# A change to a kernel

A Trainium2 kernel in raw Bass. Each change is traced through the code before it is run; then its result is given, and at the end why.

## The inputs

The reference program's inputs, by name, type and shape:

~~~text
L0_attn_x: float32 [1, 2048, 256]
L0_attn_W_qkv: float32 [256, 768]
L0_attn_W_o: float32 [256, 256]
L0_ffn_w_gate_up: float32 [2048, 256]
L0_ffn_w_proj: float32 [256, 1024]
L1_attn_Wq: float32 [256, 256]
L1_attn_bq: float32 [256]
L1_attn_Wk: float32 [256, 256]
L1_attn_bk: float32 [256]
L1_attn_Wv: float32 [256, 256]
L1_attn_bv: float32 [256]
L1_attn_Wo: float32 [256, 256]
L1_attn_bo: float32 [256]
L1_ffn_w_gate: float32 [256, 1024]
L1_ffn_w_up: float32 [256, 1024]
L1_ffn_w_down: float32 [1024, 256]
~~~

## The kernel

This version passes the check below. Parts that the changes do not touch are left out, as marked.

~~~python
from collections import namedtuple
from contextlib import ExitStack
import numpy as np
import concourse.bass as bass
from concourse import mybir
F32 = mybir.dt.float32
F32R = mybir.dt.float32r
BF16 = mybir.dt.bfloat16
ALU = mybir.AluOpType
ACT = mybir.ActivationFunctionType
AX = mybir.AxisListType
P = 128
TOK = 2048
D = 256
NT = TOK // P
BLK = 512
NB = TOK // BLK
TPB = BLK // P
KD = D // P
HEADS = 16
HD = D // HEADS
HID = 4 * D
NCH = HID // P
GCH = 4
GROUP = 64
HG = 4
NG = HEADS // HG
VW = 32
SROWS = 6 * HD
Q_PARTS = (0, 0, 1, 0, 2, 1)
K_PARTS = (0, 1, 0, 2, 0, 1)
LN_EPS = 1e-5
RMS_EPS = float(np.finfo(np.float32).eps)
NEG = -3.0e38
def ds(a, n):
    return bass.ds(a, n)
def named(g, nc, prefix, names):
    sems = [nc.alloc_semaphore(name=f"{prefix}_{n}") for n in names.split()]
    g.sems += sems
    return namedtuple("Semaphores", names)(*sems)
class Shared:
    pass
def recycle(nc, g):
    nc.all_engine_barrier()
    nc.clear_and_free_semaphores(g.sems)
    nc.all_engine_barrier()
    g.sems = []
def blocks_of(eng, body):
    body(0)
    with eng.Fori(1, NB - 1) as b:
        body(b)
    body(NB - 1)
def is_first(b):
    return isinstance(b, int) and b == 0
def is_last(b):
    return isinstance(b, int) and b == NB - 1
LN_SEMS = "stat aggr var rstd xn tr xhi xlo"
def dve_stats(e, g, s, b):
    for j in range(TPB):
        ins = e.bn_stats(g.stats[:, j, :], g.x[:, ds(b * TPB + j, 1), :].rearrange("p a d -> p (a d)"))
    ins.then_inc(s.stat, 1)
    e.wait_ge(s.stat, b + 1)
    e.tensor_copy(g.fence[:, 0:1], g.stats[:, 0, 0:1])
    for j in range(TPB):
        ins = e.bn_aggr(g.mv[:, j, :], g.stats[:, j, :])
    ins.then_inc(s.aggr, 1)
    e.wait_ge(s.aggr, b + 1)
    e.tensor_scalar(g.var[:, :], g.mv[:, :, 1], LN_EPS, None, ALU.add).then_inc(s.var, 1)
def dve_normalise(e, g, s, b):
    e.wait_ge(s.rstd, b + 1)
    if not is_first(b):
        e.wait_ge(s.tr, b)
    for j in range(TPB):
        ins = e.tensor_scalar(g.xn[:, j, :], g.x[:, ds(b * TPB + j, 1), :].rearrange("p a d -> p (a d)"),
                              g.mv[:, j, 0:1], g.rstd[:, j:j + 1], ALU.subtract, ALU.mult)
    ins.then_inc(s.xn, 1)
def dve_layernorm(e, g, s, b):
    dve_stats(e, g, s, b)
    dve_normalise(e, g, s, b)
def pool_rstd(e, g, s, b):
    e.wait_ge(s.var, b + 1)
    e.tensor_tensor(g.rstd[:, :], g.var[:, :], g.mhalf[:, :], ALU.pow).then_inc(s.rstd, 1)
def pe_transpose(e, g, s, b, src, bank=0):
    for k in range(KD):
        for j in range(TPB):
            ins = e.transpose(g.ps[:, bank + k, j * P:(j + 1) * P], src(j, k), g.ident[:, :])
    ins.then_inc(s.tr, 1)
def act_hi(e, g, s, b, bank=0):
    e.wait_ge(s.tr, b + 1)
    for k in range(KD):
        e.activation(g.xh[:, k, :], g.ps[:, bank + k, :], ACT.Copy).then_inc(s.xhi, 1)
def dve_lo(e, g, s, b, bank=0):
    for k in range(KD):
        e.wait_ge(s.xhi, b * KD + k + 1)
        e.tensor_tensor(g.xl[:, k, :], g.ps[:, bank + k, :], g.xh[:, k, :].bitcast(F32), ALU.subtract).then_inc(s.xlo, 1)
def setup_phase(nc, g, a):
    NW = KD * 2 * HID + NCH * D
    C = 512
    with ExitStack() as ctx:
        s = named(g, nc, "set", "cst xin w wb ab sums sc pos neg wh df done misc")
        raw = ctx.enter_context(nc.sbuf_tensor("set_raw", [P, NW], F32))
        wb = ctx.enter_context(nc.sbuf_tensor("set_wb", [P, NW], BF16))
        ab = ctx.enter_context(nc.sbuf_tensor("set_abs", [P, NW], BF16))
        ones = ctx.enter_context(nc.sbuf_tensor("set_ones", [P, P], BF16))
        sc = ctx.enter_context(nc.sbuf_tensor("set_scale", [P, NW], BF16))
        thr = ctx.enter_context(nc.sbuf_tensor("set_thr", [P, 2, C], F32))
        pos = ctx.enter_context(nc.sbuf_tensor("set_pos", [P, 2, C], BF16))
        neg = ctx.enter_context(nc.sbuf_tensor("set_neg", [P, 2, C], BF16))
        n = NW // C
        block = ctx.enter_context(nc.Block())
        @block.sync
        def _(e):
            e.dma_start(g.cst[:, :], a["consts"]).then_inc(s.cst, 16)
            e.dma_start(raw[:, 0:KD * 2 * HID].rearrange("p (k h) -> p k h", k=KD),
                        a["w_gu"].rearrange("(k p) h -> p k h", p=P)).then_inc(s.w, 16)
            e.dma_start(raw[:, KD * 2 * HID:].rearrange("p (c d) -> p c d", c=NCH),
                        a["w_pj"].rearrange("(c p) d -> p c d", p=P)).then_inc(s.w, 16)
            e.dma_start(g.x[:, :, :], a["x"].rearrange("(t p) d -> p t d", p=P)).then_inc(s.xin, 16)
            e.wait_ge(s.xin, 16)
        @block.gpsimd
        def _(e):
            e.memset(g.mhalf[:, :], -0.5)
            e.memset(g.one_col[:, :], 1.0)
            e.memset(g.one_row[:, :], 1.0).then_inc(s.misc, 1)
            e.wait_ge(s.misc, 1)
        @block.scalar
        def _(e):
            e.wait_ge(s.w, 32)
            for c in range(n):
                e.activation(wb[:, c * C:(c + 1) * C], raw[:, c * C:(c + 1) * C], ACT.Copy).then_inc(s.wb, 1)
                e.wait_ge(s.wb, c + 1)
                e.activation(ab[:, c * C:(c + 1) * C], wb[:, c * C:(c + 1) * C], ACT.Abs).then_inc(s.ab, 1)
        @block.tensor
        def _(e):
            e.wait_ge(s.cst, 17)
            for c in range(n):
                e.wait_ge(s.ab, c + 1)
                if c >= 4:
                    e.wait_ge(s.sc, c - 3)
                e.matmul(g.ps[:, c % 4, :], ones[:, :], ab[:, c * C:(c + 1) * C],
                         start=True, stop=True).then_inc(s.sums, 1)
        @block.vector
        def _(e):
            e.wait_ge(s.cst, 16)
            e.tensor_copy(g.identb[:, :], g.ident[:, :])
            e.tensor_copy(g.later[:, :], g.cst[:, 2 * P + BLK:3 * P + BLK])
            e.tensor_copy(ones[:, :], g.cst[:, P + BLK:2 * P + BLK]).then_inc(s.cst, 1)
            for c in range(n):
                cs = slice(c * C, (c + 1) * C)
                h = c % 2
                e.wait_ge(s.sums, c + 1)
                e.tensor_scalar(sc[:, cs], g.ps[:, c % 4, :], 1.0 / GROUP, 1e-8, ALU.mult, ALU.max).then_inc(s.sc, 1)
                e.wait_ge(s.sc, c + 1)
                e.tensor_scalar(thr[:, h, :], sc[:, cs], 257.0 / 512.0, None, ALU.mult).then_inc(s.pos, 1)
                e.wait_ge(s.pos, 2 * c + 1)
                e.tensor_tensor(pos[:, h, :], ab[:, cs], thr[:, h, :], ALU.is_gt).then_inc(s.pos, 1)
                e.wait_ge(s.pos, 2 * c + 2)
                e.tensor_tensor(pos[:, h, :], pos[:, h, :], sc[:, cs], ALU.mult).then_inc(s.neg, 1)
                e.tensor_scalar(neg[:, h, :], wb[:, cs], 0.0, 2.0, ALU.is_gt, ALU.mult).then_inc(s.neg, 1)
                e.wait_ge(s.neg, 2 * c + 2)
                e.scalar_tensor_tensor(out=neg[:, h, :], in0=neg[:, h, :], scalar=-1.0, in1=pos[:, h, :],
                                       op0=ALU.add, op1=ALU.mult).then_inc(s.wh, 1)
                e.wait_ge(s.wh, c + 1)
                e.tensor_tensor(pos[:, h, :], neg[:, h, :], wb[:, cs], ALU.subtract).then_inc(s.df, 1)
                e.wait_ge(s.df, c + 1)
                e.tensor_tensor(g.wt[:, cs], wb[:, cs], pos[:, h, :], ALU.add).then_inc(s.done, 1)
            e.wait_ge(s.done, n)
def split_phase(nc, g, name, loads, small=()):
    with ExitStack() as ctx:
        s = named(g, nc, name, "w hi lo sm")
        widths = [int(np.prod(dims)) for _, dims, _, _ in loads]
        raw = ctx.enter_context(nc.sbuf_tensor(f"{name}_raw", [P, sum(widths)], F32))
        C = 1024
        block = ctx.enter_context(nc.Block())
        offs = np.cumsum([0] + widths)
        def pieces():
            for i, w in enumerate(widths):
                for c in range(0, w, C):
                    yield i, c, min(C, w - c)
        @block.sync
        def _(e):
            for i, (dram, dims, _, _) in enumerate(loads):
                e.dma_start(raw[:, offs[i]:offs[i + 1]].rearrange("p (k n) -> p k n", k=dims[0]), dram).then_inc(s.w, 16)
            for dst, src in small:
                e.dma_start(dst, src).then_inc(s.sm, 16)
            if small:
                e.wait_ge(s.sm, 16 * len(small))
        @block.scalar
        def _(e):
            e.wait_ge(s.w, 16 * len(loads))
            for i, c, m in pieces():
                e.activation(loads[i][2][:, c:c + m], raw[:, offs[i] + c:offs[i] + c + m], ACT.Copy).then_inc(s.hi, 1)
        @block.vector
        def _(e):
            for q, (i, c, m) in enumerate(pieces()):
                e.wait_ge(s.hi, q + 1)
                ins = e.tensor_tensor(loads[i][3][:, c:c + m], raw[:, offs[i] + c:offs[i] + c + m],
                                      loads[i][2][:, c:c + m].bitcast(F32), ALU.subtract)
                ins.then_inc(s.lo, 1)
            e.wait_ge(s.lo, q + 1)
def ffn_phase(nc, g, name, ternary, out=None):
    names = LN_SEMS + " gu silu mul hhi hlo dnh dn res"
    names += " sq sqc sqs ms inv" if ternary else " abs cmp sum rank keep"
    names += " out" if out is not None else ""
    with ExitStack() as ctx:
        s = named(g, nc, name, names)
        def sb(n, shape, dt):
            return ctx.enter_context(nc.sbuf_tensor(f"{name}_{n}", shape, dt))
        g.xh, g.xl = sb("xh", [P, KD, BLK], F32R), sb("xl", [P, KD, BLK], F32R)
        g.xn = sb("xn", [P, TPB, D], F32)
        h32 = sb("h", [P, 2, GCH, BLK], F32)
        hh, hl = sb("hh", [P, 2, GCH, BLK], F32R), sb("hl", [P, 2, GCH, BLK], F32R)
        sil = sb("silu", [P, 2, BLK], F32)
        if ternary:
            sq = sb("sq", [P, 2, BLK], F32)
            ssq = sb("ssq", [P, 2, BLK], F32)
            ms, inv = sb("ms", [P, TPB], F32), sb("inv", [P, TPB], F32)
            w_up = [g.wt[:, 0:KD * 2 * HID].rearrange("p (k h) -> p k h", k=KD)]
            w_dn = [g.wt[:, KD * 2 * HID:].rearrange("p (c d) -> p c d", c=NCH)]
            terms = [(0, 0), (0, 1)]
            hs = h32
            slots, TB = (0, 2, 0, 2, 0, 2, 0, 2), 4
        else:
            ab = sb("abs", [P, 2, GCH, BLK], F32)
            win = sb("win", [P, 6, BLK], BF16)
            rank = sb("rank", [P, GCH, BLK], BF16)
            w_up = [t[:, :].rearrange("p (k h) -> p k h", k=KD) for t in (g.wgu_h, g.wgu_l)]
            w_dn = [t[:, :].rearrange("p (c d) -> p c d", c=NCH) for t in (g.wdn_h, g.wdn_l)]
            terms = [(0, 0), (0, 1), (1, 0)]
            hs = ab
            slots, TB = (0, 2, 4, 0, 2, 4, 0, 4), 2
        xp, hp = [g.xh, g.xl], [hh, hl]
        block = ctx.enter_context(nc.Block())
        @block.tensor
        def _(e):
            def gate_up(b, c):
                n = b * NCH + c
                if ternary:
                    if not (is_first(b) and c < 2):
                        e.wait_ge(s.mul, n - 1)
                elif not (is_first(b) and c < 3) and c != 1:
                    e.wait_ge(s.mul, n - 1 if c in (0, NCH - 1) else n - 2)
                for half in range(2):
                    col = half * HID + c * P
                    for k in range(KD):
                        if c == 0 and half == 0:
                            e.wait_ge(s.xlo, b * KD + k + 1)
                        for q, (w, x) in enumerate(terms):
                            ins = e.matmul(g.ps[:, slots[c] + half, :], w_up[w][:, k, col:col + P], xp[x][:, k, :],
                                           start=k == 0 and q == 0, stop=k == KD - 1 and q == len(terms) - 1)
                ins.then_inc(s.gu, 1)
            def down(b, u):
                e.wait_ge(s.hlo, b * NCH + u * GCH + GCH)
                if u == 0 and not is_first(b):
                    e.wait_ge(s.res, b)
                for j in range(TPB):
                    todo = [(i, w, x) for i in range(GCH) for w, x in terms]
                    for q, (i, w, x) in enumerate(todo):
                        ins = e.matmul(g.ps[:, 6 + j // 2, (j % 2) * D:(j % 2 + 1) * D], hp[x][:, u, i, j * P:(j + 1) * P],
                                       w_dn[w][:, u * GCH + i, :], start=u == 0 and q == 0 and j % 2 == 0,
                                       stop=u == 1 and q == len(todo) - 1, skip_group_check=True)
                ins.then_inc(s.dn if u else s.dnh, 1)
            def squares(b):
                e.wait_ge(s.sqc, b * NCH + NCH)
                for j in range(TPB):
                    for u in range(2):
                        ins = e.matmul(g.ps[:, 4, j:j + 1], ssq[:, u, j * P:(j + 1) * P], g.one_col[:, :],
                                       start=j == 0 and u == 0, stop=u == 1, skip_group_check=True)
                ins.then_inc(s.sqs, 1)
            def transposes(b):
                e.wait_ge(s.xn, b + 1)
                if not is_first(b):
                    if ternary and not (isinstance(b, int) and b == 1):
                        e.wait_ge(s.ms, b - 1)
                    if not ternary:
                        e.wait_ge(s.mul, b * NCH - 3)
                pe_transpose(e, g, s, b, lambda j, k: g.xn[:, j, k * P:(k + 1) * P], TB)
            def body(b):
                for c in range(NCH):
                    gate_up(b, c)
                    if ternary:
                        if c == 2 and not is_first(b):
                            squares(b - 1)
                            down(b - 1, 1)
                        if c == NCH - 1:
                            down(b, 0)
                    elif not is_first(b):
                        if c == 2:
                            down(b - 1, 0)
                        if c == 5:
                            down(b - 1, 1)
                    if c == NCH - 2 and not is_last(b):
                        transposes(b + 1)
            transposes(0)
            blocks_of(e, body)
            if ternary:
                squares(NB - 1)
            else:
                down(NB - 1, 0)
            down(NB - 1, 1)
        @block.scalar
        def _(e):
            def silu(b, c):
                n = b * NCH + c
                e.wait_ge(s.gu, n + 1)
                if not (is_first(b) and c < 2):
                    e.wait_ge(s.mul, n - 1)
                e.activation(sil[:, c % 2, :], g.ps[:, slots[c], :], ACT.Silu).then_inc(s.silu, 1)
            def hi(b, c):
                if not ternary:
                    e.wait_ge(s.keep, b * NCH + c + 1)
                if not is_first(b):
                    e.wait_ge(s.dn if c >= GCH else s.dnh, b)
                e.activation(hh[:, c // GCH, c % GCH, :], hs[:, c // GCH, c % GCH, :], ACT.Copy).then_inc(s.hhi, 1)
            def side(b, c):
                n = b * NCH + c
                e.wait_ge(s.mul, n + 1)
                if ternary:
                    hi(b, c)
                    if not (is_first(b) and c < 2):
                        e.wait_ge(s.sqc, n - 1)
                    e.activation(sq[:, c % 2, :], h32[:, c // GCH, c % GCH, :], ACT.Square).then_inc(s.sq, 1)
                else:
                    if not is_first(b):
                        e.wait_ge(s.hlo, n - NCH + 1)
                    e.activation(ab[:, c // GCH, c % GCH, :], h32[:, c // GCH, c % GCH, :], ACT.Abs).then_inc(s.abs, 1)
            def body(b):
                for c in range(NCH):
                    if c == NCH - 1 and not is_last(b):
                        e.wait_ge(s.gu, b * NCH + NCH)
                        act_hi(e, g, s, b + 1, TB)
                    silu(b, c)
                    if c:
                        side(b, c - 1)
                    elif not is_first(b):
                        side(b - 1, NCH - 1)
                    if not ternary and c == GCH - 1 and not is_first(b):
                        for i in range(GCH):
                            hi(b - 1, GCH + i)
                    if not ternary and c == NCH - 1:
                        for i in range(GCH):
                            hi(b, i)
            act_hi(e, g, s, 0, TB)
            blocks_of(e, body)
            side(NB - 1, NCH - 1)
            if not ternary:
                for i in range(GCH):
                    hi(NB - 1, GCH + i)
        @block.vector
        def _(e):
            def multiply(b, c):
                n = b * NCH + c
                e.wait_ge(s.silu, n + 1)
                if not is_first(b):
                    e.wait_ge(s.sq if ternary else s.abs, n - NCH + 1)
                e.tensor_tensor(h32[:, c // GCH, c % GCH, :], sil[:, c % 2, :], g.ps[:, slots[c] + 1, :],
                                ALU.mult).then_inc(s.mul, 1)
            def lo(b, c):
                e.wait_ge(s.hhi, b * NCH + c + 1)
                e.tensor_tensor(hl[:, c // GCH, c % GCH, :], h32[:, c // GCH, c % GCH, :],
                                hh[:, c // GCH, c % GCH, :].bitcast(F32), ALU.subtract).then_inc(s.hlo, 1)
            PAIRS = [(0, 1), (0, 2), (0, 3), (1, 2), (1, 3), (2, 3)]
            def choose(b, u, i):
                un = b * 2 + u
                if i == 0:
                    e.wait_ge(s.abs, b * NCH + u * GCH + GCH)
                if i < 2:
                    for q in range(3 * i, 3 * i + 3):
                        ins = e.tensor_tensor(win[:, q, :], ab[:, u, PAIRS[q][0], :], ab[:, u, PAIRS[q][1], :], ALU.is_ge)
                    ins.then_inc(s.cmp, 1)
                elif i == 2:
                    e.wait_ge(s.cmp, 2 * un + 2)
                    e.tensor_tensor(rank[:, 0, :], win[:, 0, :], win[:, 1, :], ALU.add)
                    e.tensor_tensor(rank[:, 1, :], win[:, 3, :], win[:, 4, :], ALU.add)
                    e.tensor_tensor(rank[:, 2, :], win[:, 5, :], win[:, 1, :], ALU.subtract)
                    e.tensor_tensor(rank[:, 3, :], win[:, 2, :], win[:, 4, :], ALU.add).then_inc(s.sum, 1)
                else:
                    e.wait_ge(s.sum, un + 1)
                    e.tensor_tensor(rank[:, 0, :], rank[:, 0, :], win[:, 2, :], ALU.add)
                    e.tensor_tensor(rank[:, 1, :], rank[:, 1, :], win[:, 0, :], ALU.subtract)
                    e.tensor_tensor(rank[:, 2, :], rank[:, 2, :], win[:, 3, :], ALU.subtract)
                    e.tensor_tensor(rank[:, 3, :], rank[:, 3, :], win[:, 5, :], ALU.add).then_inc(s.rank, 1)
                    e.wait_ge(s.rank, un + 1)
                    for m, (bound, op) in enumerate([(1.5, ALU.is_gt), (0.5, ALU.is_gt), (-0.5, ALU.is_gt), (1.5, ALU.is_lt)]):
                        e.scalar_tensor_tensor(out=ab[:, u, m, :], in0=rank[:, m, :], scalar=bound, in1=h32[:, u, m, :],
                                               op0=op, op1=ALU.mult).then_inc(s.keep, 1)
            def mean_squares(b):
                e.wait_ge(s.sqs, b + 1)
                e.tensor_scalar(ms[:, :], g.ps[:, 4, 0:TPB], 4.0 / HID, 4.0 * RMS_EPS, ALU.mult, ALU.add).then_inc(s.ms, 1)
            def residual(b):
                if ternary:
                    e.wait_ge(s.inv, b + 1)
                e.wait_ge(s.dn, b + 1)
                for j in range(TPB):
                    xt = g.x[:, ds(b * TPB + j, 1), :].rearrange("p a d -> p (a d)")
                    ins = e.scalar_tensor_tensor(out=xt, in0=g.ps[:, 6 + j // 2, (j % 2) * D:(j % 2 + 1) * D],
                                                 scalar=inv[:, j:j + 1] if ternary else 0.5, in1=xt, op0=ALU.mult, op1=ALU.add)
                ins.then_inc(s.res, 1)
            def body(b):
                for c in range(NCH):
                    if c == NCH - 1 and not is_last(b):
                        dve_lo(e, g, s, b + 1, TB)
                    multiply(b, c)
                    if ternary:
                        if c:
                            lo(b, c - 1)
                        elif not is_first(b):
                            lo(b - 1, NCH - 1)
                        if c == 3 and not is_first(b):
                            mean_squares(b - 1)
                        if c == 6 and not is_first(b):
                            residual(b - 1)
                    elif c >= GCH:
                        choose(b, 0, c - GCH)
                    elif not is_first(b):
                        choose(b - 1, 1, c)
                    if not is_last(b) and c == 1:
                        dve_stats(e, g, s, b + 1)
                    if not is_last(b) and c == 3:
                        dve_normalise(e, g, s, b + 1)
                if not ternary and not is_first(b):
                    residual(b - 1)
            dve_layernorm(e, g, s, 0)
            dve_lo(e, g, s, 0, TB)
            blocks_of(e, body)
            if ternary:
                lo(NB - 1, NCH - 1)
                mean_squares(NB - 1)
            else:
                for i in range(GCH):
                    choose(NB - 1, 1, i)
            residual(NB - 1)
            e.wait_ge(s.res, NB)
        @block.gpsimd
        def _(e):
            def lo(b, c):
                e.wait_ge(s.hhi, b * NCH + c + 1)
                e.tensor_tensor(hl[:, c // GCH, c % GCH, :], hs[:, c // GCH, c % GCH, :],
                                hh[:, c // GCH, c % GCH, :].bitcast(F32), ALU.subtract).then_inc(s.hlo, 1)
            def sum_squares(b, u):
                for i in range(1, GCH):
                    n = b * NCH + u * GCH + i
                    e.wait_ge(s.sq, n + 1)
                    if i == 1:
                        if u == 0 and not is_first(b):
                            e.wait_ge(s.sqs, b)
                        e.tensor_tensor(ssq[:, u, :], sq[:, 0, :], sq[:, 1, :], ALU.add).then_inc(s.sqc, 2)
                    else:
                        e.wait_ge(s.sqc, n)
                        e.tensor_tensor(ssq[:, u, :], ssq[:, u, :], sq[:, i % 2, :], ALU.add).then_inc(s.sqc, 1)
            def inverse(b):
                e.wait_ge(s.ms, b + 1)
                e.tensor_tensor(inv[:, :], ms[:, :], g.mhalf[:, :], ALU.pow).then_inc(s.inv, 1)
            def body(b):
                if not is_last(b):
                    pool_rstd(e, g, s, b + 1)
                if ternary:
                    sum_squares(b, 0)
                    if not is_first(b):
                        inverse(b - 1)
                    sum_squares(b, 1)
                else:
                    if not is_first(b):
                        for i in range(GCH):
                            lo(b - 1, GCH + i)
                    for i in range(GCH):
                        lo(b, i)
            pool_rstd(e, g, s, 0)
            blocks_of(e, body)
            if ternary:
                inverse(NB - 1)
            else:
                for i in range(GCH):
                    lo(NB - 1, GCH + i)
        if out is not None:
            @block.sync
            def _(e):
                for b in range(NB):
                    e.wait_ge(s.res, b + 1)
                    e.dma_start(out.rearrange("(t p) d -> p t d", p=P)[:, b * TPB:(b + 1) * TPB, :],
                                g.x[:, b * TPB:(b + 1) * TPB, :]).then_inc(s.out, 16)
                e.wait_ge(s.out, 16 * NB)
def qkv_phase(nc, g, name, rope, a):
    names = LN_SEMS + " qk p0 r1 p1 p2 v vev vtab vinit cp0 cp1 cp2 cp3 vd kl" + (" za zc tab" if rope else "")
    with ExitStack() as ctx:
        s = named(g, nc, name, names)
        def sb(n, shape, dt):
            return ctx.enter_context(nc.sbuf_tensor(f"{name}_{n}", shape, dt))
        g.xh, g.xl = sb("xh", [P, KD, BLK], F32R), sb("xl", [P, KD, BLK], F32R)
        g.xn = sb("xn", [P, TPB, D], F32)
        NM = 4
        parts = sb("parts", [P, NM, 3, BLK], BF16)
        vst = sb("vst", [P, TPB, HEADS, VW], F32)
        spare = g.y[:, :, :].rearrange("p a c -> p (a c)").rearrange("p (s n) -> p s n", n=BLK)
        z, zb, cs = spare[:, 0:NM, :], spare[:, NM:NM + 2, :], spare[:, NM + 2:NM + 4, :]
        wq = [t[:, :].rearrange("p (k n) -> p k n", k=KD) for t in (g.wqkv_h, g.wqkv_l)]
        xp = [g.xh, g.xl]
        terms = [(0, 0), (0, 1), (1, 0)]
        krows = g.krows
        cp = [s.cp0, s.cp1, s.cp2, s.cp3]
        block = ctx.enter_context(nc.Block())
        @block.tensor
        def _(e):
            def transposes(b):
                e.wait_ge(s.xn, b + 1)
                pe_transpose(e, g, s, b, lambda j, k: g.xn[:, j, k * P:(k + 1) * P])
            def body(b):
                e.wait_ge(s.xlo, b * KD + KD)
                for m in range(NM):
                    if rope and not (is_first(b) and m < 2):
                        e.wait_ge(s.za, 2 * (b * NM + m - 1))
                    if not rope and not is_first(b):
                        e.wait_ge(s.r1, (b - 1) * NM + m + 1)
                    for swapped in range(2 if rope else 1):
                        col = swapped * 3 * D + m * P
                        bank = 2 + 2 * (m % 2) + swapped if rope else 2 + m
                        todo = [(k, w, x) for k in range(KD) for w, x in terms]
                        for q, (k, w, x) in enumerate(todo):
                            ins = e.matmul(g.ps[:, bank, :], wq[w][:, k, col:col + P], xp[x][:, k, :],
                                           start=q == 0, stop=q == len(todo) - 1)
                    ins.then_inc(s.qk, 1)
                if not is_first(b):
                    e.wait_ge(s.vev, 2 * b)
                for j in range(TPB):
                    dst = g.ps[:, 6 + j // 2, (j % 2) * D:(j % 2 + 1) * D]
                    todo = [(k, w, x) for k in range(KD) for w, x in terms]
                    for q, (k, w, x) in enumerate(todo):
                        ins = e.matmul(dst, xp[x][:, k, j * P:(j + 1) * P], wq[w][:, k, 2 * D:3 * D],
                                       start=q == 0, stop=not rope and q == len(todo) - 1)
                    if rope:
                        ins = e.matmul(dst, g.one_row[:, :], g.brow[:, 0:D], start=False, stop=True)
                    if j % 2:
                        ins.then_inc(s.v, 1)
                if not is_last(b):
                    transposes(b + 1)
            transposes(0)
            blocks_of(e, body)
        @block.scalar
        def _(e):
            def second_part(b, m):
                e.wait_ge(s.r1, b * NM + m + 1)
                e.activation(parts[:, m, 1, :], z[:, m, :], ACT.Copy).then_inc(s.p1, 1)
            def body(b):
                for m in range(NM):
                    if m:
                        second_part(b, m - 1)
                    if rope:
                        e.wait_ge(s.zc, b * NM + m + 1)
                    else:
                        e.wait_ge(s.qk, b * NM + m + 1)
                    if not is_first(b):
                        e.wait_ge(cp[m], 16 * b)
                    e.activation(parts[:, m, 0, :], z[:, m, :] if rope else g.ps[:, 2 + m, :], ACT.Copy).then_inc(s.p0, 1)
                second_part(b, NM - 1)
                for v in range(2):
                    e.wait_ge(s.v, b * 2 + v + 1)
                    if v == 0:
                        if is_first(b):
                            e.wait_ge(s.vinit, 1)
                        else:
                            e.wait_ge(s.vd, 16 * b)
                    e.activation(vst[:, 2 * v:2 * v + 2, :, 0:HD],
                                 g.ps[:, 6 + v, :].rearrange("p (j h d) -> p j h d", j=2, d=HD), ACT.Copy).then_inc(s.vev, 1)
                if not is_last(b):
                    act_hi(e, g, s, b + 1)
            act_hi(e, g, s, 0)
            blocks_of(e, body)
        @block.vector
        def _(e):
            def rotate(b, m):
                n = b * NM + m
                slot = 2 + 2 * (m % 2)
                if m == 0:
                    e.wait_ge(s.tab, 32 * b + 32)
                e.wait_ge(s.qk, n + 1)
                e.scalar_tensor_tensor(out=z[:, m, :], in0=g.ps[:, slot, :], scalar=g.bqk[:, m:m + 1], in1=cs[:, 0, :],
                                       op0=ALU.add, op1=ALU.mult).then_inc(s.za, 1)
                if not (is_first(b) and m < 2):
                    e.wait_ge(s.zc, n - 1)
                e.scalar_tensor_tensor(out=zb[:, m % 2, :], in0=g.ps[:, slot + 1, :], scalar=g.bqk[:, NM + m:NM + m + 1],
                                       in1=cs[:, 1, :], op0=ALU.add, op1=ALU.mult).then_inc(s.za, 1)
            def remainder(b, m):
                e.wait_ge(s.p0, b * NM + m + 1)
                e.tensor_tensor(z[:, m, :], z[:, m, :] if rope else g.ps[:, 2 + m, :], parts[:, m, 0, :],
                                ALU.subtract).then_inc(s.r1, 1)
            def body(b):
                for m in range(NM):
                    if not is_first(b):
                        e.wait_ge(s.p2, (b - 1) * NM + m + 1)
                    if rope:
                        rotate(b, m)
                        if m:
                            remainder(b, m - 1)
                    else:
                        remainder(b, m)
                    if not is_last(b) and m == 1:
                        dve_stats(e, g, s, b + 1)
                    if not is_last(b) and m == 2:
                        dve_normalise(e, g, s, b + 1)
                if rope:
                    remainder(b, NM - 1)
                if not is_last(b):
                    dve_lo(e, g, s, b + 1)
            dve_layernorm(e, g, s, 0)
            dve_lo(e, g, s, 0)
            blocks_of(e, body)
        @block.gpsimd
        def _(e):
            e.memset(vst[:, :, :, HD + 1:VW], 0.0)
            e.memset(vst[:, :, :, HD:HD + 1], 1.0).then_inc(s.vinit, 1)
            def third_part(b, m):
                e.wait_ge(s.p1, b * NM + m + 1)
                e.tensor_tensor(parts[:, m, 2, :], z[:, m, :], parts[:, m, 1, :], ALU.subtract).then_inc(s.p2, 1)
            def body(b):
                for m in range(NM):
                    if rope:
                        e.wait_ge(s.za, 2 * (b * NM + m + 1))
                        e.tensor_tensor(z[:, m, :], z[:, m, :], zb[:, m % 2, :], ALU.add).then_inc(s.zc, 1)
                    if m:
                        third_part(b, m - 1)
                    if not is_last(b) and m == 1:
                        pool_rstd(e, g, s, b + 1)
                third_part(b, NM - 1)
            pool_rstd(e, g, s, 0)
            blocks_of(e, body)
        @block.sync
        def _(e):
            def tables(b):
                for t in range(2):
                    e.dma_start(cs[:, t, :], a["rope"][t, :, ds(b * BLK, BLK)]).then_inc(s.tab, 16)
            def load_k(b):
                for c in range(NM // 2, NM):
                    e.wait_ge(cp[c], 16 * b + 16)
                for sec in range(6):
                    e.dma_start(g.kt[sec * HD:(sec + 1) * HD, :, ds(b * BLK, BLK)],
                                a["qk_scratch"][K_PARTS[sec], 1, :, ds(b * BLK, BLK)].rearrange("(h d) t -> d h t", d=HD)).then_inc(s.kl, 16)
            if rope:
                tables(0)
            e.dma_start(g.kt[SROWS:krows, :, :], a["kx"][0:krows - SROWS]).then_inc(s.vtab, 16)
            for b in range(NB):
                for m in range(NM):
                    if rope and m == NM - 1 and b < NB - 1:
                        e.wait_ge(s.za, 2 * NM * (b + 1))
                        tables(b + 1)
                    e.wait_ge(s.p2, b * NM + m + 1)
                    dst = a["qk_scratch"][:, m // 2, m % 2 * P:(m % 2 + 1) * P, b * BLK:(b + 1) * BLK]
                    e.dma_start(dst.rearrange("a p t -> p a t"), parts[:, m, :, :]).then_inc(cp[m], 16)
                    if m == 0 and b:
                        load_k(b - 1)
                e.wait_ge(s.vev, 2 * b + 2)
                e.dma_start(a["v_scratch"][:, b * TPB:(b + 1) * TPB, :],
                            vst[:, :, :, :].rearrange("p j h w -> p j (h w)")).then_inc(s.vd, 16)
            load_k(NB - 1)
            e.wait_ge(s.kl, 96 * NB)
            e.wait_ge(s.vd, 16 * NB)
            e.wait_ge(s.vtab, 16)
            for c in range(NM):
                e.wait_ge(cp[c], 16 * NB)
def attention_phase(nc, g, name, a, qx):
    names = "ql qrest vl0 vl1 vl2 vl3 amm mx cfin cp ct ctc cdma st ex pv ose ot ri y"
    with ExitStack() as ctx:
        s = named(g, nc, name, names)
        def sb(n, shape, dt):
            return ctx.enter_context(nc.sbuf_tensor(f"{name}_{n}", shape, dt))
        krows = g.krows
        xrows = krows - SROWS
        qt = sb("qt", [krows, HEADS, BLK], BF16)
        vg = sb("vg", [P, NT, HG * VW], F32)
        pr = sb("probs", [P, 2, HG, BLK], F32)
        junk = sb("junk", [P, TPB, BLK], BF16)
        mp = sb("maxima", [P, HG * TPB, NB], F32)
        cneg = sb("cneg", [P, HG, TPB], F32)
        crem = sb("crem", [P, HG, TPB], F32)
        crow = sb("crow", [P, TPB, 3 * HG], BF16)
# ... lines 675 to 681 left out
        QLOAD = 7 * 16
        def n_units(qb, hg):
            return sum(NG * TPB * (q + 1) for q in range(qb)) + hg * (TPB * (qb + 1))
        def n_max(qb, hg):
            return sum(NG * HG * TPB * (q + 1) for q in range(qb)) + hg * (HG * TPB * (qb + 1))
        def step(qb, hg):
            return NG * qb + hg
        def very_first(qb, hg):
            return qb == 0 and isinstance(hg, int) and hg == 0
        def steps(eng, body):
            for qb in range(NB):
                later = (qb + 1,) if qb < NB - 1 else (None,)
                if qb:
                    with eng.Fori(0, NG - 2) as hg:
                        body(qb, hg, qb, hg + 1, qb, hg + 2)
                else:
                    body(0, 0, 0, 1, 0, 2)
                    body(0, 1, 0, 2, 0, 3)
                body(qb, NG - 2, qb, NG - 1, later[0], 0)
                body(qb, NG - 1, later[0], 0, later[0], 1)
        def key_tiles(qb):
            return [(TPB * qb + r, r * P) for r in range(TPB)] + [(t, 0) for t in range(TPB * qb)]
        def row_unit(qb):
            return TPB * (qb + 1) - (4 if qb else 3)
        def row_place(qb):
            return 2 + 3 * (row_unit(qb) + 1)
        def early_items(qb):
            return 0 if qb is None else HG * TPB * (qb + 1) // 5
        def max_done(qb, nqb, at):
            if nqb is None:
                return 0
            n, early = HG * TPB * (nqb + 1), early_items(nqb)
            return min(n, early + -(-(n - early) * at // (row_place(qb) - (4 if qb else 2))))
        def max_early(qb, aqb, at):
            places = 3 * TPB * (qb + 1) - row_place(qb)
            return max(0, -(-early_items(aqb) * (at - row_place(qb)) // places))
        def max_items(qb):
            return [(h, t, c) for h in range(HG) for t in range(TPB) for c in range(qb + 1)]
# ... lines 720 to 768 left out
            def maxima_rows(qb, hg):
                e.wait_ge(s.cfin, step(qb, hg) + 1)
                for t in range(TPB):
                    ins = e.transpose(psb[0:3 * HG, t * P:(t + 1) * P], crow[:, t, :], g.identb[:, :])
                ins.then_inc(s.ct, 1)
            def output(st):
                e.wait_ge(s.ose, st)
                for t in range(TPB):
                    ins = e.transpose(ps_o[:, t, :], osb[:, t * P:(t + 1) * P], g.ident[:, :])
                ins.then_inc(s.ot, 1)
# ... lines 779 to 782 left out
                def advance(at):
                    nonlocal done, early
                    for k in range(done, max_done(qb, nqb, at)):
                        max_product(nqb, nhg, k, max_items(nqb)[k])
                        done = k + 1
                    for k in range(early, max_early(qb, aqb, at)):
                        max_product(aqb, ahg, k, max_items(aqb)[k])
                        early = k + 1
# ... lines 791 to 813 left out
        def _(e):
            def maxima(qb, hg, first, end):
                n = n_max(qb, hg)
                for k, (h, t, c) in list(enumerate(max_items(qb)))[first:end]:
                    if c < qb:
                        e.wait_ge(s.amm, n + k + 1 + (c == qb - 1))
                    elif qb == 0:
                        e.wait_ge(s.amm, n + k + 1)
                        e.tensor_copy(g.fence[:, k % 4:k % 4 + 1], g.mhalf[:, 0:1])
                    w = BLK if c < qb else (t + 1) * P
                    src = g.ps[:, 5 + (k + 1) % 3, 0:w]
                    dst = mp[:, h * TPB + t, c:c + 1]
                    if c < qb:
                        e.tensor_reduce(dst, src, AX.X, ALU.max).then_inc(s.mx, 1)
                    else:
                        e.tensor_tensor_reduce(out=junk[:, t, 0:w], in0=src, in1=mask[:, BLK - w:BLK], scale=1.0, scalar=NEG,
                                               op0=ALU.add, op1=ALU.max, accum_out=dst).then_inc(s.mx, 1)
            def finish_maxima(qb, hg):
                e.wait_ge(s.mx, n_max(qb, hg) + HG * TPB * (qb + 1))
                st = step(qb, hg)
                e.tensor_reduce(cneg[:, :, :].rearrange("p h t -> p (h t)"), mp[:, :, 0:qb + 1], AX.X, ALU.max,
                                negate=True).then_inc(s.cp, 1)
                e.wait_ge(s.cp, 4 * st + 1)
                if not very_first(qb, hg):
                    e.wait_ge(s.ct, st)
                cr = crow[:, :, :].rearrange("p t (a h) -> p a h t", a=3)
                e.tensor_copy(cr[:, 0], cneg[:, :, :]).then_inc(s.cp, 1)
                e.wait_ge(s.cp, 4 * st + 2)
                e.tensor_tensor(crem[:, :, :], cneg[:, :, :], cr[:, 0], ALU.subtract).then_inc(s.cp, 1)
                e.wait_ge(s.cp, 4 * st + 3)
                e.tensor_copy(cr[:, 1], crem[:, :, :]).then_inc(s.cp, 1)
                e.wait_ge(s.cp, 4 * st + 4)
                e.tensor_tensor(cr[:, 2], crem[:, :, :], cr[:, 1], ALU.subtract).then_inc(s.cfin, 1)
            def normalise(st):
                e.wait_ge(s.ot, st)
                po = ps_o.rearrange("p t (h w) -> p t h w", h=HG)
                e.reciprocal(rinv[:, :, :], po[:, :, :, HD]).then_inc(s.ri, 1)
                e.wait_ge(s.ri, st)
                yv = g.y[:, ds((st - 1) * TPB, TPB), :].rearrange("p t (h d) -> p t h d", h=HG)
                e.tensor_tensor(yv, po[:, :, :, 0:HD], rinv[:, :, :].unsqueeze(3).broadcast_to([P, TPB, HG, HD]),
                                ALU.mult).then_inc(s.y, 1)
            def body(qb, hg, nqb, nhg, aqb, ahg):
                before = max_done(qb, nqb, 2)
                if nqb is not None:
                    maxima(nqb, nhg, early_items(nqb), before)
                if not very_first(qb, hg):
                    normalise(step(qb, hg))
                if nqb is not None:
                    maxima(nqb, nhg, before, None)
                    finish_maxima(nqb, nhg)
                if aqb is not None:
                    maxima(aqb, ahg, 0, early_items(aqb))
            maxima(0, 0, 0, None)
            finish_maxima(0, 0)
            maxima(0, 1, 0, early_items(0))
            steps(e, body)
            normalise(NG * NB)
            e.wait_ge(s.y, NG * NB)
        @block.scalar
        def _(e):
            def rows(qb, hg):
                st = step(qb, hg)
                e.wait_ge(s.ct, st + 1)
                if not very_first(qb, hg):
                    e.wait_ge(s.cdma, 16 * st)
                e.activation(ctt[:, :], psb[0:3 * HG, 0:BLK], ACT.Copy).then_inc(s.ctc, 1)
            def body(qb, hg, nqb, nhg, aqb, ahg):
                for u, (kt, off) in enumerate(key_tiles(qb)):
                    un = n_units(qb, hg) + u
                    for pair in range(2):
                        e.wait_ge(s.st, 2 * un + pair + 1)
                        if pair == 0 and not (qb == 0 and isinstance(hg, int) and hg == 0 and u < 2):
                            e.wait_ge(s.pv, un - 1)
                        e.activation(pr[:, u % 2, 2 * pair:2 * pair + 2, off:BLK], g.ps[:, 2 * pair:2 * pair + 2, off:BLK],
                                     ACT.Exp, scale=HD ** -0.5).then_inc(s.ex, 1)
                    if u == row_unit(qb) + 1 and nqb is not None:
                        rows(nqb, nhg)
                e.wait_ge(s.pv, n_units(qb, hg) + TPB * (qb + 1))
                if not very_first(qb, hg):
                    e.wait_ge(s.ot, step(qb, hg))
                e.activation(osb[:, :], g.ps[:, 4, :], ACT.Copy).then_inc(s.ose, 1)
            rows(0, 0)
            steps(e, body)
        @block.sync
        def _(e):
            def load_q(qb, hg, n, loaded):
                for sec in range(6):
                    e.dma_start(qt[sec * HD:(sec + 1) * HD, ds(hg, n), :],
                                a["qk_scratch"][Q_PARTS[sec], 0, ds(hg * HD, n * HD), qb * BLK:(qb + 1) * BLK]
                                .rearrange("(h d) t -> d h t", d=HD)).then_inc(loaded, 16)
                e.dma_start(qt[SROWS:krows, ds(hg, n), :], qx[0:xrows, ds(hg, n), qb * BLK:(qb + 1) * BLK]).then_inc(loaded, 16)
            def load_v(j, hg):
                e.dma_start(vg[:, j * TPB:(j + 1) * TPB, :],
                            a["v_scratch"][:, j * TPB:(j + 1) * TPB, ds(hg * HG * VW, HG * VW)]).then_inc(vl[j], 16)
            def rows(qb, hg):
                e.wait_ge(s.ctc, step(qb, hg) + 1)
                e.dma_start(qt[SROWS:SROWS + 3, ds(hg * HG, HG), :], ctt[:, :]).then_inc(s.cdma, 16)
            def body(qb, hg, nqb, nhg):
                st = step(qb, hg)
                if nqb is not None:
                    order = [nqb] + list(range(nqb))
                    for j in order:
                        if j <= qb:
                            used = TPB if j == qb else TPB + TPB * (j + 1)
                            if used == TPB * (qb + 1):
                                rows(nqb, nhg)
                            e.wait_ge(s.pv, n_units(qb, hg) + used)
                        load_v(j, nhg)
                if qb < NB - 1:
                    e.wait_ge(s.st, 2 * n_units(qb, hg) + 2 * TPB * (qb + 1))
                    e.wait_ge(s.ql, QLOAD * (st + 1))
                    if st == 1:
                        e.wait_ge(s.qrest, QLOAD)
                    load_q(qb + 1, hg * HG, HG, s.ql)
            load_v(0, 0)
            load_q(0, 0, HG, s.ql)
            load_q(0, HG, HEADS - HG, s.qrest)
            rows(0, 0)
            for st in range(NB * NG):
                last = st == NB * NG - 1
                body(st // NG, st % NG, None if last else (st + 1) // NG, None if last else (st + 1) % NG)
            e.wait_ge(s.cdma, 16 * NG * NB)
def project_phase(nc, g, name, bias):
    with ExitStack() as ctx:
        s = named(g, nc, name, "tr xhi xlo o res")
        def sb(n, shape, dt):
            return ctx.enter_context(nc.sbuf_tensor(f"{name}_{n}", shape, dt))
# ... lines 941 to 945 left out
        def _(e):
            def transposes(b):
                yv = g.y[:, :, :].rearrange("p (b a t) c -> p b a t c", b=NB, a=NG)
                for a in range(NG):
                    k, r = a // (NG // KD), a % (NG // KD) * HG * HD
                    for j in range(TPB):
                        ins = e.matmul(g.ps[r:r + HG * HD, k, j * P:(j + 1) * P], yv[:, b, a, j, :], g.ident[:, :],
                                       start=True, stop=True)
                ins.then_inc(s.tr, 1)
            for b in range(NB):
                if b:
                    e.wait_ge(s.xlo, b * KD)
                transposes(b)
                e.wait_ge(s.xlo, b * KD + KD)
                if b:
                    e.wait_ge(s.res, b)
                for j in range(TPB):
                    todo = [(k, w, x) for k in range(KD) for w, x in [(0, 0), (0, 1), (1, 0)]]
                    for q, (k, w, x) in enumerate(todo):
                        ins = e.matmul(g.ps[:, 4 + j, 0:D], xp[x][:, k, j * P:(j + 1) * P], wo[w][:, k, :],
                                       start=q == 0, stop=not bias and q == len(todo) - 1)
                    if bias:
                        ins = e.matmul(g.ps[:, 4 + j, 0:D], g.one_row[:, :], g.brow[:, D:2 * D], start=False, stop=True)
                    ins.then_inc(s.o, 1)
        @block.scalar
        def _(e):
            with e.Fori(0, NB) as b:
                act_hi(e, g, s, b)
        @block.vector
        def _(e):
            with e.Fori(0, NB) as b:
                dve_lo(e, g, s, b)
                for j in range(TPB):
                    e.wait_ge(s.o, b * TPB + j + 1)
                    xt = g.x[:, ds(b * TPB + j, 1), :].rearrange("p a d -> p (a d)")
                    ins = e.tensor_tensor(xt, g.ps[:, 4 + j, 0:D], xt, ALU.add)
                ins.then_inc(s.res, 1)
            e.wait_ge(s.res, NB)
def build(nc, a, out):
    with ExitStack() as ctx:
        def sb(n, shape, dt, c=ctx):
            return c.enter_context(nc.sbuf_tensor(n, shape, dt))
        g = Shared()
        g.sems = []
        g.ps = ctx.enter_context(nc.psum_tensor("psum", [P, 8, 512], F32))
# ... lines 991 to 1014 left out
        def kmajor(ap):
            return ap.rearrange("(k p) n -> p k n", p=P)
# ... lines 1017 to 1034 left out
def shape_constants():
# ... lines 1036 to 1064 left out
    rope = np.stack([np.tile(np.cos(angle).T, (P // HD, 1)), np.tile((np.sin(angle) * sign).T, (P // HD, 1))])
    return {"consts": consts, "kx": kx.astype(bf), "qx_alibi": qx.astype(bf), "qx_rope": np.zeros((3, HEADS, TOK), bf),
            "rope": rope.astype(f32)}
def kernel(**inputs):
# ... lines 1069 to 1073 left out
    def members(w):
        return w.reshape(2, P, 4, -1).transpose(0, 2, 1, 3).reshape(HID, -1)
# ... lines 1076 to 1092 left out
    a = {n: nc.dram_tensor(f"in_{n}", v.shape, _mybir.dt.from_np(v.dtype), kind="ExternalInput").ap() for n, v in arrays.items()}
    a["qk_scratch"] = nc.dram_tensor("qk_scratch", (3, 2, D, TOK), BF16, kind="Internal").ap()
    a["v_scratch"] = nc.dram_tensor("v_scratch", (P, NT, HEADS * VW), F32, kind="Internal").ap()
    out = nc.dram_tensor("out_x", (TOK, D), _mybir.dt.float32, kind="ExternalOutput").ap()
# ... lines 1097 to 1100 left out
~~~

## The check

Each version is built for the chip and then run in the instruction-level simulator with its race detector on. The run must end, and the outputs must be finite and agree with the reference within bounds. A version can fail by a data race, a semaphore race, a deadlock, NaN or inf, wrong values, a read of memory that it has not written, or a refusal by the build. The simulator fills memory that was never written with NaN and refuses most reads of bytes that still belong to an earlier tile.

## Change 1, to the kernel above

~~~diff
--- before.py
+++ after.py
@@ -285,9 +285,9 @@
                         if c == NCH - 1:
                             down(b, 0)
                     elif not is_first(b):
-                        if c == 2:
+                        if c == 3:
                             down(b - 1, 0)
-                        if c == 5:
+                        if c == 6:
                             down(b - 1, 1)
                     if c == NCH - 2 and not is_last(b):
                         transposes(b + 1)
@@ -334,25 +334,25 @@
                         side(b, c - 1)
                     elif not is_first(b):
                         side(b - 1, NCH - 1)
-                    if not ternary and c == GCH - 1 and not is_first(b):
+                    if not ternary and c == 0 and not is_first(b):
+                        for i in range(GCH):
+                            hi(b - 1, i)
+                    if not ternary and c == GCH and not is_first(b):
                         for i in range(GCH):
                             hi(b - 1, GCH + i)
-                    if not ternary and c == NCH - 1:
-                        for i in range(GCH):
-                            hi(b, i)
             act_hi(e, g, s, 0, TB)
             blocks_of(e, body)
             side(NB - 1, NCH - 1)
             if not ternary:
-                for i in range(GCH):
-                    hi(NB - 1, GCH + i)
+                for i in range(NCH):
+                    hi(NB - 1, i)
         @block.vector
         def _(e):
             def multiply(b, c):
                 n = b * NCH + c
                 e.wait_ge(s.silu, n + 1)
                 if not is_first(b):
-                    e.wait_ge(s.sq if ternary else s.abs, n - NCH + 1)
+                    e.wait_ge(s.sq if ternary else s.keep, n - NCH + 1)
                 e.tensor_tensor(h32[:, c // GCH, c % GCH, :], sil[:, c % 2, :], g.ps[:, slots[c] + 1, :],
                                 ALU.mult).then_inc(s.mul, 1)
             def lo(b, c):
@@ -416,7 +416,7 @@
                         choose(b - 1, 1, c)
                     if not is_last(b) and c == 1:
                         dve_stats(e, g, s, b + 1)
-                    if not is_last(b) and c == 3:
+                    if not is_last(b) and c == (3 if ternary else 5):
                         dve_normalise(e, g, s, b + 1)
                 if not ternary and not is_first(b):
                     residual(b - 1)
@@ -461,17 +461,15 @@
                     sum_squares(b, 1)
                 else:
                     if not is_first(b):
-                        for i in range(GCH):
-                            lo(b - 1, GCH + i)
-                    for i in range(GCH):
-                        lo(b, i)
+                        for i in range(NCH):
+                            lo(b - 1, i)
             pool_rstd(e, g, s, 0)
             blocks_of(e, body)
             if ternary:
                 inverse(NB - 1)
             else:
-                for i in range(GCH):
-                    lo(NB - 1, GCH + i)
+                for i in range(NCH):
+                    lo(NB - 1, i)
         if out is not None:
             @block.sync
             def _(e):
~~~

### Trace

1. The hunks in order; the changed branches lie on the non-ternary path.
 - PE `body`: `down(b - 1, 0)` moves from c == 2 to 3 and `down(b - 1, 1)` from 5 to 6 (banks 6 and 7; hh, hl; `hlo`, `res`, `dnh`, `dn`).
 - ACT `body`: `hi(b-1, 0..3)` now comes at c == 0 of block b instead of `hi(b, 0..3)` at c == 7. `hi(b-1, 4..7)` moves from c == 3 to 4, and the tail issues all eight (hh, ab; `keep`, `hhi`).
 - DVE `multiply`: the wait on `s.abs` becomes one on `s.keep`, same value (h32).
 - DVE `body`: `dve_normalise(b + 1)` moves from c == 3 to 5 (xn; `rstd`, `tr`, `xn`).
 - Pool `body`: all eight `lo(b - 1, i)` run in block b; the tail runs eight (hl; `hhi`, `hlo`).

2. Counting semaphores. ACT issues `hi` in the order (0,0..3), (0,4..7), (1,0..3) and so on. Blocks 1, 2 and 3 issue those of blocks 0, 1 and 2, and the tail issues block 3, making 32 `hhi` increments. Pool issues `lo` in the same order, 32 times, with waits hhi >= b*8+c+1. For blocks 1 and 2, b is a loop value, so `hi(b-1, ...)` is not "first" and waits dnh or dn >= b-1. At b = 1 that is 0, which is already met. `side(b-1, 7)` at b = 1 waits hlo >= 0. No wait asks for a count that is never reached.

3. Is ab overwritten while `hi` or `lo` still needs the preceding block's values? `side(b, c)` waits `e.wait_ge(s.hlo, n - NCH + 1)`. For b = 1, c = 0 that is hlo >= 1, i.e. `lo(0,0)` done; that operation itself waited for `hhi` 1. So both readers of ab[0,0] have finished. For c = 4 it is hlo >= 5, and for c = 7, issued at c = 0 of block 2, hlo >= 8. Each slot's last reader is covered.

4. Can those abs waits now deadlock, since `hi` comes later? ACT in block 1 runs silu(1,0), side(0,7), hi(0,0..3), silu(1,1), side(1,0), on to silu(1,4), side(1,3), hi(0,4..7), silu(1,5), side(1,4).
 side(1,0) needs hlo 1, whose hi precedes it. side(1,3) needs hlo 4, also preceded. side(1,4) needs hlo 5, and hi(0,4) is at c = 4, before it. The last possible place for each is respected.

5. Is Pool able to reach `lo(0,0)` in time? Pool's block 1 starts with `pool_rstd(2)`, waiting var >= 3, from `dve_stats` at DVE c = 1. DVE must pass multiply(1,0), choose(0,1,0), multiply(1,1) and choose(0,1,1). choose(0,1,0) waits abs >= 8, given by side(0,7) at ACT c = 0. multiply(1,1) waits silu 10; silu(1,1) is issued before side(1,0) and waits mul >= 8, all of block 0. The hi(0,0..3) before it need keep >= 4, from choose(0,0,3) at DVE c = 7 of block 0. So var comes without Pool's lo, and no cycle closes. The last block skips rstd.

6. Does hi(0,4..7) have its keeps? It needs keep 5..8, from choose(0,1,3) at DVE c = 3, after multiply(1,3). That needs silu(1,3), which ACT issued at c = 3. Next, choose(1,0,0) at DVE c = 4 waits abs >= 12, from side(1,3), which ACT issues before hi(0,4..7). That order also holds.

7. The new wait in `multiply`: keep >= n-7. At (1,0) it is keep >= 1, available since the end of block 0. At (1,4), n = 12, it is 5; choose(0,1,3) was issued at c = 3, earlier on DVE's own queue, so DVE does not wait for something behind itself. At (3,7) it is 24, issued at c = 3 of block 3.
 Does dropping `abs` expose ACT's read of h32? A keep of unit u exists only after choose's `e.wait_ge(s.abs, b * NCH + u * GCH + GCH)`, covering four Abs reads of that unit. The new wait covers both the Abs read and the keep's read of h32. `hi` and `lo` use `hs = ab`, not h32, on this path. Covered.

8. PE. In block 1 at c = 3, after gate_up(1,3), down(0,0) waits hlo >= 4. That follows hi(0,0..3) and steps 4 and 5, needing only gate_up(1,0) and (1,1) from PE. At c = 6 down(0,1) waits hlo >= 8, needing hi(0,4..7) at ACT c = 4 and thus gu of (1,4), already issued. In block 3 the same holds with hlo 20 and 24. In the tail, down(3,0) waits hlo >= 28 and res >= 3, and down(3,1) waits hlo >= 32.
 Does residual close a cycle? residual(b-1) ends DVE's body b and waits dn >= b, from PE c = 6; PE does not need that residual until c == 3 of the next block, or the tail, where down(b,0) waits res >= b. At the tail, hi(3,0..3) needs dnh >= 3, hi(3,4..7) needs dn >= 3 and keep 32; DVE runs choose(3,1,·) after residual(2). All reachable.

9. Are hh or hl overwritten while down reads them? hi(1,0..3), in block 2 at c = 0, waits dnh >= 1, which means down(0,0) finished in block 1. hi(1,4..7) waits dn >= 1. Pool's hl write waits on the matching hhi, so it follows the same down. Down's banks 6 and 7 get one `start` per bank at u == 0; u == 1 comes next with nothing between in those banks. The Trainium skill says a first matmul clears written bits for its bank by quadrants. j = 0 and j = 2 start before their bank neighbours, so the groups remain intact.

10. The normalise move. At DVE c = 5 of block b it waits rstd >= b+2 (Pool's first act in block b) and tr >= b+1 (the previous reading of xn). PE's transposes at c = 6 wait xn >= b+2 and mul >= 8b+5, the latter releasing banks 2 and 3 after chunk 4. Does DVE c = 5 need PE c = 6? multiply(b,5) needs gu(b,5), which precedes; choose(b,0,1) needs nothing more. PE then proceeds to gate_up(b,7), whose gu releases act_hi at ACT c = 7, and dve_lo waits xhi. g.mv and g.rstd are not rewritten until the following block's statistics; Pool's next rstd waits for the next var. Between c = 1 and c = 5 DVE only adds choose and multiply, which touch neither. Nothing breaks here.

11. PSUM between engines: gate_up's mul waits are unchanged, with slots 0, 2, 4 separated from down's 6 and 7. Moving down later on PE does not remove a wait. residual still waits `dn` and down(b,0) still waits `res`, so DVE and PE do not meet in 6 or 7. The Trainium skill asks for semaphore guarding by bank, and these waits give it.

12. No operand, dtype or allocation changes, so no new build restriction appears. The riskiest new access is Abs writing ab for block b while block b-1's selected values have only lately been split; `e.wait_ge(s.hlo, n - NCH + 1)` closes it, and the hi preceding each such wait on ACT keeps it live. The forecast is that the version passes.

Verdict before the run: it passes the check (chance of passing: 94 in 100).

### Result

The version passed the check.

## Why change 1 passed

A near version failed with a data race:

~~~text
RaceCondition: Single-core race (core 0)
WRITE(ffn1a_h) without proper synchronization with prior op READ(ffn1a_h) which is DVE instruction #1635, but this WRITE is only synchronized with DVE instructions through #1634.
Prior Instruction I-12611 : DVE TensorScalarPtr wait:S[ffn1a_rank]>=1 out=[dt.float32@ffn1a_abs_set:[[4096, 128], [1, 512]]] in=[dt.bfloat16@ffn1a_rank_set:[[2048, 128], [1, 512]], 1.5, dt.float32@ffn1a_h_set:[[4096, 128], [1, 512]]] op0=AluOpType.is_gt reverse0=False op1=AluOpType.mult reverse1=False apply_transpose=False is_tensor_scalar_addr=False is_scalar_tensor_tensor=True is_tensor_tensor_scan=False negate_second_output=False  update:S[ffn1a_keep]++1
[cut]
~~~

From that version to this one:

~~~diff
--- before.py
+++ after.py
@@ -353,5 +353,5 @@
                 e.wait_ge(s.silu, n + 1)
                 if not is_first(b):
-                    e.wait_ge(s.sq if ternary else s.abs, n - NCH + 1)
+                    e.wait_ge(s.sq if ternary else s.keep, n - NCH + 1)
                 e.tensor_tensor(h32[:, c // GCH, c % GCH, :], sil[:, c % 2, :], g.ps[:, slots[c] + 1, :],
                                 ALU.mult).then_inc(s.mul, 1)
~~~

The place most likely to break is `multiply` at (1,0). It overwrites `h32[:, 0, 0]`, which the first keep operation of `choose(0, 0, 3)` reads as `in1=h32[:, u, m, :]`. Both run on DVE, and the message shows that the checker wants a wait between them.

Before the change the order was indirect. ACT ran `hi(0, 0..3)`, which waits on `s.keep`, at c == 7 of block 0, ahead of silu(1,0), so `e.wait_ge(s.silu, n + 1)` implied the keeps. The change puts those `hi` calls behind silu(1,0), and `hi(0, 4..7)` behind silu(1,4). The silu wait at c = 0 and c = 4 therefore no longer covers them. A wait on `s.abs` shows only that Abs has read the slot; the keeps come later.

The near version still had `s.abs`. Its message names the prior read: a DVE TensorScalarPtr with `wait:S[ffn1a_rank]>=1`, bound 1.5 and `is_gt`, which is u = 0, m = 0 of block 0. The unordered write to `ffn1a_h` is likely `multiply(1, 0)`, since the writer is cut.

With `s.keep` and `n - NCH + 1`, (1,0) waits for 1 and (1,4) for 5, exactly the keep of the same slot. A keep also follows the unit's Abs reads, through `choose`'s wait on `s.abs`.

On a chip. No chip run of this version is shown, and a pass in the simulator leaves that open.

The trace in hindsight. The forecast was right. Step 7 decided it: the keep wait "covers both the Abs read and the keep's read of h32", with the counts 1, 5 and 24, which recount correctly. It did not see that moving `hi` past silu(1,0) and silu(1,4) removed the earlier protection. Step 12 accordingly named the Abs write to ab as the riskiest access, although the near version failed on `ffn1a_h`. The pass settles, for the simulator, the deadlock questions of steps 4 to 6, 8 and 10. No step rested on left-out lines.

To carry over. When a change moves an operation that waits on a semaphore behind another on the same engine, check which buffers relied on the second one's increment to imply that wait, and whether a direct wait now names each buffer's last reader, same-engine readers included.
